# GNN residual-norm kernel: re-cut update periods near the end, an earlier penultimate update, and reordered count, update and residual matmuls

A Trainium2 kernel in Tile, reviewed for correctness before it was run.

## The reference

~~~python
import numpy as np
import jax
import jax.numpy as jnp
def _softmax(x, axis=-1):
    return jax.nn.softmax(x, axis=axis)
def _gelu(x):
    return jax.nn.gelu(x, approximate=True)
def _silu(x):
    return jax.nn.silu(x)
def _sigmoid(x):
    return jax.nn.sigmoid(x)
def _layernorm(x, axis=-1, eps=1e-05):
    m = jnp.mean(x, axis=axis, keepdims=True)
    v = jnp.var(x, axis=axis, keepdims=True)
    return (x - m) / jnp.sqrt(v + eps)
def _scatter_add(tgt, idx, src, axis=0):
    return tgt.at[idx].add(src)
def _segment_sum(src, seg, n):
    return jax.ops.segment_sum(src, seg, n)
kernel_name = 'mk_gnn_resnorm_d1_gnn_r8_f4eb6c'
def setup_inputs(seed: int=0):
    np.random.seed(seed)
    _w = jnp.asarray
    def _rec_inputs():
        import jax
        import jax.numpy as jnp
        _gk = jax.random.key(seed)
        x = -0.0005121 + 1.001 * jax.random.normal(jax.random.fold_in(_gk, 1), (12500, 64), jnp.float32)
        src = jax.random.randint(jax.random.fold_in(_gk, 2), (200000,), 0, 12500, jnp.int32)
        dst = jnp.minimum((12500 * jax.random.uniform(jax.random.fold_in(_gk, 3), (200000,)) ** 2.0).astype(jnp.int32), 99999)
        _o = jnp.argsort(dst, stable=True)
        src = src[_o]
        dst = dst[_o]
        edge_attr_32 = 0.000216709 + 1.00012 * jax.random.normal(jax.random.fold_in(_gk, 12), (200000, 32), jnp.float32)
        return (x, src, dst, edge_attr_32)
    x, src, dst, edge_attr_32 = _rec_inputs()
    def _L0_gnn_setup():
        import jax, jax.numpy as jnp
        import numpy as np
        N_NODES = 6250
        N_EDGES = 100000
        D_NODE = 64
        D_EDGE = 32
        D_HID = 128
        def _mlp(x, W1, b1, W2, b2):
            return jax.nn.relu(x @ W1 + b1) @ W2 + b2
        key = jax.random.key(seed)
        ks = jax.random.split(key, 12)
        inp = {'nodes': jax.random.normal(ks[0], (N_NODES, D_NODE), dtype=jnp.float32), 'row': jax.random.randint(ks[1], (N_EDGES,), 0, N_NODES, dtype=jnp.int32), 'col': jax.random.randint(ks[2], (N_EDGES,), 0, N_NODES, dtype=jnp.int32), 'edge_features': jax.random.normal(ks[3], (N_EDGES, D_EDGE), dtype=jnp.float32)}
        d_in_msg = 2 * D_NODE + D_EDGE
        inp['mW1'] = jax.random.normal(ks[4], (d_in_msg, D_HID), dtype=jnp.float32) / np.sqrt(d_in_msg)
        inp['mb1'] = jnp.zeros((D_HID,), dtype=jnp.float32)
        inp['mW2'] = jax.random.normal(ks[5], (D_HID, D_NODE), dtype=jnp.float32) / np.sqrt(D_HID)
        inp['mb2'] = jnp.zeros((D_NODE,), dtype=jnp.float32)
        d_in_upd = 2 * D_NODE
        inp['uW1'] = jax.random.normal(ks[6], (d_in_upd, D_HID), dtype=jnp.float32) / np.sqrt(d_in_upd)
        inp['ub1'] = jnp.zeros((D_HID,), dtype=jnp.float32)
        inp['uW2'] = jax.random.normal(ks[7], (D_HID, D_NODE), dtype=jnp.float32) / np.sqrt(D_HID)
        inp['ub2'] = jnp.zeros((D_NODE,), dtype=jnp.float32)
        return inp
    _L0_gnn_all = _L0_gnn_setup()
    _L0_gnn_in = {k: v for k, v in _L0_gnn_all.items() if k in ('mW1', 'mb1', 'mW2', 'mb2', 'uW1', 'ub1', 'uW2', 'ub2')}
    del _L0_gnn_all
    return {'x': x, 'src': src, 'dst': dst, 'edge_attr_32': edge_attr_32, 'L0_gnn_mW1': _L0_gnn_in['mW1'], 'L0_gnn_mb1': _L0_gnn_in['mb1'], 'L0_gnn_mW2': _L0_gnn_in['mW2'], 'L0_gnn_mb2': _L0_gnn_in['mb2'], 'L0_gnn_uW1': _L0_gnn_in['uW1'], 'L0_gnn_ub1': _L0_gnn_in['ub1'], 'L0_gnn_uW2': _L0_gnn_in['uW2'], 'L0_gnn_ub2': _L0_gnn_in['ub2']}
def reference(x, src, dst, edge_attr_32, L0_gnn_mW1, L0_gnn_mb1, L0_gnn_mW2, L0_gnn_mb2, L0_gnn_uW1, L0_gnn_ub1, L0_gnn_uW2, L0_gnn_ub2):
    import jax
    import jax.numpy as jnp
    def _L0_gnn_ref(nodes, row, col, edge_features, mW1, mb1, mW2, mb2, uW1, ub1, uW2, ub2):
        import jax, jax.numpy as jnp
        import numpy as np
        N_NODES = 6250
        N_EDGES = 100000
        D_NODE = 64
        D_EDGE = 32
        D_HID = 128
        def _mlp(x, W1, b1, W2, b2):
            return jax.nn.relu(x @ W1 + b1) @ W2 + b2
        msg_in = jnp.concatenate([nodes[row], nodes[col], edge_features], axis=-1)
        messages = _mlp(msg_in, mW1, mb1, mW2, mb2)
        aggregated = jax.ops.segment_sum(messages, col, num_segments=nodes.shape[0])
        upd_in = jnp.concatenate([nodes, aggregated], axis=-1)
        return _mlp(upd_in, uW1, ub1, uW2, ub2)
    x = _layernorm(x + _L0_gnn_ref(x, src, dst, edge_attr_32, L0_gnn_mW1, L0_gnn_mb1, L0_gnn_mW2, L0_gnn_mb2, L0_gnn_uW1, L0_gnn_ub1, L0_gnn_uW2, L0_gnn_ub2), axis=-1)
    return x
_drawn_inputs = setup_inputs
def setup_inputs(seed=0):
    import zlib
    import numpy as np
    out = dict(_drawn_inputs(seed))
    spreads = {'L0_gnn_mb1': (0.0, 0.1),
     'L0_gnn_mb2': (0.0, 0.1),
     'L0_gnn_ub1': (0.0, 0.311),
     'L0_gnn_ub2': (0.0, 0.1)}
    factors = {}
    for name, (base, spread) in spreads.items():
        noise = np.random.default_rng([zlib.crc32(name.encode()), seed]).standard_normal(out[name].shape)
        drawn = base * np.exp(spread * noise) if base else spread * noise
        out[name] = jnp.asarray(drawn.astype(out[name].dtype))
    for name, factor in factors.items():
        out[name] = (out[name] * factor).astype(out[name].dtype)
    return out
~~~

## The kernel before

This version passed the check below.

Parts that the change does not touch are left out, as marked.

~~~python
from contextlib import ExitStack
import numpy as np
import concourse.bass as bass
import concourse.tile as tile
from concourse import mybir
from concourse.masks import make_identity
from concourse._compat import with_exitstack
F32 = mybir.dt.float32
I32 = mybir.dt.int32
AF = mybir.ActivationFunctionType
ALU = mybir.AluOpType
AX = mybir.AxisListType
ET = mybir.EngineType
P = 128
N, D, DE, DH = 12500, 64, 32, 128
E = 200000
EPS = 1e-5
NB = -(-N // P)
NPAD = NB * P
NT = -(-E // P)
SUB = 6
SUP = 12
NSUP = -(-NT // SUP)
NTP = NSUP * SUP
EPAD = NTP * P
NSUB = -(-NT // SUB)
WIN = 32
TPP = -(-NTP // P)
EBULK = TPP * P * P
PADDST = -100000
PADWIN = 1000000
EK, SK = (0, P - DE), (DE, DE + WIN)
ROWB = 9
XG = 10
NCH = 8
HB = NCH // 2
EARLY = NCH * P
GE = 26
BS = 11
UB = 4
NCOL = (-(-N // P) + UB) * P
UN = 448
UW = UN + WIN
ONE = D - 1
LS = 8
def shared(g):
    return next((n for n in (12, 6, 4, 3, 2) if n * 2 * N * P * (g + 1) <= (WIN - 8) * E * NSUP), 1)
def opener(t):
    return t - t % SUP % shared(t // SUP)
def listed(s):
    return sorted({opener(t) for t in range(s * SUB, (s + 1) * SUB)})
LISTS = [t for s in range(NSUP * SUP // SUB) for t in (listed(s) + [listed(s)[-1]] * LS)[:LS]]
XCOLS = NB * P
XBASE = 8320
U8 = mybir.dt.uint8
YBASE = XBASE + 4 * XCOLS
FIRST, GAPS = 16, (3, 2)
COPIED = []
while FIRST + sum(GAPS) * (len(COPIED) // len(GAPS)) + sum(GAPS[:len(COPIED) % len(GAPS)]) < NSUB - 6:
    COPIED.append(FIRST + sum(GAPS) * (len(COPIED) // len(GAPS)) + sum(GAPS[:len(COPIED) % len(GAPS)]))
RNDS = -(-len(COPIED) // len(GAPS))
LAST = 4 * (N - 1)
ACTS, CHUNK = 64, 8
def updates():
    def node(s):
        return N * min(1.0, s * SUB * P / E) ** 2
    at = [0]
    for s in range(1, NSUB):
        if s > at[-1] and node(s + 1) - node(at[-1]) > UN - WIN:
            at.append(s)
    return at
UPD = updates()
UL = min(UB, -(-int(N * (1 - (UPD[-1] * SUB * P / E) ** 2) + WIN) // P)) * P
@with_exitstack
def gnn_kernel(ctx: ExitStack, tc: tile.TileContext, x1T, x, eT, e_rows, src, src_row, dst, dst_row, wlist, wrow, wnext, whalf,
               mW1, mb1, mW2, mb2, uW1, ub1, uW2, ub2, out):
    nc = tc.nc
    const = ctx.enter_context(tc.tile_pool(name="const", bufs=1))
    dram = ctx.enter_context(tc.tile_pool(name="dram", bufs=1, space=bass.MemoryType.DRAM))
    psum = ctx.enter_context(tc.tile_pool(name="psum", bufs=2, space=bass.MemoryType.PSUM))
    A = dram.tile([NPAD, DH], F32, name="tab_a")
    B = dram.tile([NPAD, DH], F32, name="tab_b")
    B0 = dram.tile([EARLY, DH], F32, name="tab_b0")
    BF = mybir.dt.bfloat16
    K = len(UPD)
    xtop = const.tile([P, XCOLS], F32, name="xtop")
    xbot = const.tile([P, XCOLS], F32, name="xbot")
    src_s = const.tile([P, NT], I32, name="src_s")
    wint = const.tile([1, len(LISTS)], I32, name="wint")
    past = const.tile([1, 1], F32, name="past")
    cols = const.tile([RNDS * len(GAPS), 2 * P], I32, name="cols")
    col_a = const.tile([RNDS * len(GAPS), P, 2], I32, name="col_a")
    w1b = const.tile([P, DH], F32, name="w1b")
    b1 = const.tile([P, DH], F32, name="b1")
    sums_s = [const.tile([P, UW], F32, name=f"sums_s{k}") for k in range(2)]
    xw = [const.tile([P, UB * P], F32, name=f"xw{k}") for k in range(2)]
    hT = const.tile([DH, UB * P], F32, name="hTu")
    rhs = [const.tile([P, SUP // 2, DH], F32, name=f"rhs{k}") for k in range(2)]
    operand = [const.tile([P, SUP // 2, P], F32, name=f"l{k}") for k in range(3)]
    w1a = const.tile([P, DH], F32, name="w1a")
    w2 = const.tile([DH, D], F32, name="w2")
    b2c = const.tile([D, 1], F32, name="b2c")
    u1a = const.tile([D, DH], F32, name="u1a")
    uz = const.tile([P, DH], F32, name="uz")
    ub1_s = const.tile([DH, 1], F32, name="ub1_s")
    u2 = const.tile([DH, D], F32, name="u2")
    ux = const.tile([P, D], F32, name="ux")
    w2u = const.tile([DH, DH], F32, name="w2u")
    ident = const.tile([P, P], F32, name="ident")
    eps = const.tile([P, 1], F32, name="eps")
    ones = const.tile([P, 1], F32, name="ones")
    slot_i = const.tile([P, WIN], I32, name="slot_i")
    pidx_i = const.tile([P, 1], I32, name="pidx_i")
    pidx = const.tile([P, 1], F32, name="pidx")
    one = const.tile([P, 1], BF, name="one")
    zero_b = const.tile([P, UW], BF, name="zero_b")
    cpool = ctx.enter_context(tc.tile_pool(name="cpsum", bufs=1, space=bass.MemoryType.PSUM))
    cps = cpool.tile([P, WIN + SUP], F32, name="cps")
    slot = cps[:, :WIN]
    drc = const.tile([P, NT], F32, name="drc")
    flag_i = const.tile([1, 1], I32, name="flag_i")
    usup = const.tile([1, K], I32, name="usup")
    ustep = const.tile([1, K], I32, name="ustep")
    woff = const.tile([1, len(LISTS)], I32, name="woff")
    wh = const.tile([P, NTP // 2], I32, name="wh")
    wa = const.tile([SUP, NSUP], I32, name="wa")
    wb = const.tile([SUP, NSUP], I32, name="wb")
    rows = ctx.enter_context(tc.tile_pool(name="rows", bufs=ROWB))
    xg = {}
    def frees(s):
        a = (XG + 1) // 2 + s - XG - ROWB
        return min(2 * a + 1, XG - 1) if a < (XG + 1) // 2 else XG + a - (XG + 1) // 2
    def tiles(s):
        return range(s * SUB, min((s + 1) * SUB, NT))
    def gathered_tiles(s):
        return tiles(s)[:SUB - 2 * (s in COPIED)]
    def gather(s):
        if s >= XG or s % 2 == 0:
            buf = rows.tile([P, SUB, DH], F32, name="xg")
        else:
            buf = xg[s - 1][0]
        if s < XG:
            a = buf.rearrange("p k (b d) -> p (k b) d", d=D)[:, s % 2 * SUB:(s % 2 + 1) * SUB, :]
        else:
            a = buf.rearrange("p (b k) d -> p k b d", b=2)
        for i, t in enumerate(gathered_tiles(s)):
            nc.gpsimd.indirect_dma_start(
                out=a[:, i, :] if s < XG else a[:, i // 2, i % 2, :], out_offset=None, in_=A[:, :] if s >= XG else x[:, :],
                in_offset=bass.IndirectOffsetOnAxis(ap=src_s[:, t:t + 1], axis=0))
        xg[s] = buf, a
    with tc.tile_pool(name="sup", bufs=2) as sup, tc.tile_pool(name="work", bufs=2) as work, tc.manual_schedule():
        L, S, SB, xs, hs, pcs, sums = {}, {}, {}, {}, {}, {}, {}
        pt = psum.tile([P, SUB // 2, P], F32, name="pt", tag="sums")
        def loadd(g):
# ... lines 155 to 161 left out
        def select(g, at=None):
# ... lines 163 to 173 left out
            s = sup.tile([P, SUP, WIN], F32, name="sel")
# ... lines 175 to 203 left out
        def transpose(s):
            a = xg.pop(s)[1]
            xt = work.tile([P, SUB // 2, P], F32, name="xt", bufs=1)
# ... lines 207 to 219 left out
        def portion(s, total, unit):
            rate, found = sum(GAPS) / len(GAPS), []
            begin = min(c - 2 - (j + 1) * rate for j, c in enumerate(COPIED[:len(GAPS)]))
            for j, c in enumerate(COPIED):
                lo, hi = (min(-(-int(total * (s + d - begin - j * rate) / rate * 16 + 0.5) // (16 * unit)) * unit, total) for d in (0, 1))
                lo = max(lo, 0)
                if lo < hi:
                    if c not in xc:
                        xc[c] = work.tile([P, P], F32, name="xc")
                    found.append((xc[c], j % len(GAPS) * RNDS + j // len(GAPS), lo, hi))
            return found
        def addresses(k, a, m, engine):
# ... lines 232 to 234 left out
            v = [w.with_bounds(min_val=base, max_val=base + LAST, guaranteed_mod_val=0, out_of_modulus=4)
                 for w, base in zip(v, (XBASE, YBASE) * (m - a))]
            return [(e, x8[:, bass.ds(v[2 * (e - a)] - XBASE, 4)], y8[:, bass.ds(v[2 * (e - a) + 1] - YBASE, 4)])
                    for e in range(a, m)]
        def share(todo, part, of):
            n = -(-len(todo) // of)
            todo = todo[part * n:part * n + n]
            while todo:
                o, k, a = todo[0]
                m = min(len([t for t in todo if t[1] == k]), CHUNK // 2)
                todo = todo[m:]
                yield o, k, a, a + 2 * m
# ... lines 247 to 258 left out
        def parts(n):
            if n == SUB:
                return [(slice(0, 2), SUB // 2)]
            return [(slice(b, b + 1), (n - b + 1) // 2) for b in range(2) if n > b]
        def edge_part(s):
            n = len(tiles(s))
            g, j = divmod(s, SUP // SUB)
            pc = psum.tile([P, 2, 4, DH], F32, name="pc")[:, :, :SUB // 2]
            for i in range(n):
                k, b = divmod(i, 2)
                q, m = 64 * b, j * SUB // 2 + k
                w = m if shared(g) == 1 else (j * SUB + i) // shared(g)
                copied = s in COPIED and i >= SUB - 2
                nc.tensor.matmul(pc[:, b, k, :], L[g][q:q + 64, m, :], rhs[g % 2][q:q + 64, w, :],
                                 start=s >= XG or k == 0, stop=s >= XG and not copied)
                if copied:
                    nc.tensor.matmul(pc[:, b, k, :], xc[s][q:q + 64], w1a[q:q + 64], start=False, stop=True)
            pcs[s] = pc
        def node_part(s):
            n = len(tiles(s))
            pc = pcs.pop(s)
            h = work.tile([P, 2, SUB // 2, DH], F32, name="h")
            if s < XG:
                xt = xs.pop(s)
                for i in range(n):
                    k, b = divmod(i, 2)
                    q = 64 * b
                    nc.tensor.matmul(pc[:, b, k, :], xt[q:q + 64, k, :], w1a[q:q + 64], start=False,
                                     stop=i + 2 >= n)
                nc.scalar.activation(h, pc, AF.Relu)
            else:
                a = xg.pop(s)[0].rearrange("p (b k) f -> p b k f", b=2)
                if s in COPIED:
                    m = SUB // 2 - 1
                    nc.vector.tensor_tensor(h[:, :, :m], pc[:, :, :m], a[:, :, :m], op=ALU.add)
                    nc.scalar.activation(h[:, :, :m], h[:, :, :m], AF.Relu)
                    nc.scalar.activation(h[:, :, m:], pc[:, :, m:], AF.Relu)
                for b, m in parts(n) if s not in COPIED else []:
                    nc.vector.tensor_tensor(h[:, b, :m], pc[:, b, :m], a[:, b, :m], op=ALU.add)
                    nc.scalar.activation(h[:, b, :m], h[:, b, :m], AF.Relu)
            hs[s] = h
        def opened(u):
            ps = psum.tile([DH, UW], F32, name="sums")
            pn = psum.tile([1, UW], F32, name="cnt", bufs=1)
            nc.tensor.matmul(ps, zero_b[:, :P], zero_b, start=True, stop=False)
            sums[u] = ps, pn
        def collect(s):
            n = len(tiles(s))
            g, j = divmod(s, SUP // SUB)
            k0 = j * SUB
            u = period[s]
            ends = s == NSUB - 1 or period[s + 1] != u
            if s == 0 or period[s - 1] != u:
                opened(u)
            ps, pn = sums[u]
            h = hs.pop(s)
            at = [t for t in listed(s) if t < NT]
            _, ws = nc.values_load_multi_w_load_instructions(
                woff[0:1, s * LS:s * LS + len(at)], engines=[ET.PE], min_val=0, max_val=UW - WIN,
                skip_runtime_bounds_check_because="they are limited to this")
            ws = [ws[at.index(opener(t))] for t in tiles(s)]
            for i in range(n):
                nc.tensor.matmul(ps[:, bass.ds(ws[i], WIN)], h[:, i % 2, i // 2, :], S[g][:, k0 + i, :],
                                 start=False, stop=ends and i == n - 1)
            if s == 0 or period[s - 1] != u:
                nc.tensor.matmul(pn, zero_b[:, 0:1], zero_b, start=True, stop=False)
            for i in range(n):
                nc.tensor.matmul(pn[:, bass.ds(ws[i], WIN)], one, SB[g][:, k0 + i, :, 1], start=False,
                                 stop=ends and i == n - 1)
        def carry(u):
            d = nc.values_load(ustep[0:1, u:u + 1], engines=[ET.PE], min_val=0, max_val=UW - WIN,
                               skip_runtime_bounds_check_because="they are limited to this")
            ps, pn = sums[u]
            nc.tensor.matmul(ps[:, :WIN], ident, sums_s[(u - 1) % 2][:, bass.ds(d, WIN)], start=False, stop=False)
            nc.tensor.matmul(pn[:, :WIN], ident[:, 0:1], xw[(u - 1) % 2][:, bass.ds(d, WIN)], start=False, stop=False)
        def close(u):
            ps, pn = sums.pop(u)
            nc.scalar.copy(sums_s[u % 2], ps)
            nc.scalar.copy(xw[u % 2][0:1, :UW], pn)
        us = {}
        def width(u):
            return UN if u + 1 < K else UL
        def blocks(u):
            return UB if u + 1 < K else UL // P
        def columns(u):
            n0 = nc.values_load(usup[0:1, u:u + 1], engines=[ET.SP], min_val=0, max_val=N - 1,
                                skip_runtime_bounds_check_because="destinations are node numbers")
            nc.sync.dma_start(xw[u % 2][ONE:, :width(u)], x1T[:, bass.ds(n0, width(u))])
            us[u] = n0
        def update(u):
            n = width(u)
            pu = psum.tile([DH, UN], F32, name="pu", tag="pc")[:, :n]
            nc.tensor.matmul(pu, w2u, sums_s[u % 2][:, :n], start=True, stop=False)
            nc.tensor.matmul(pu, uz, xw[u % 2][:, :n], start=False, stop=True)
            pus[u] = pu
        def activated(u):
            nc.scalar.activation(hT[:, :width(u)], pus.pop(u), AF.Relu, bias=ub1_s)
        pus = {}
        def residual(u):
            py = psum.tile([P, UB, D], F32, name="py", tag="pc")
            for i in range(blocks(u)):
                nc.tensor.matmul(py[:, i], xw[u % 2][:, i * P:(i + 1) * P], ux, start=True, stop=False)
                nc.tensor.matmul(py[:, i], hT[:, i * P:(i + 1) * P], u2, start=False, stop=True)
            ys[u] = py
        def evacuate(u):
            y = work.tile([P, UB, D], F32, name="y")
            nc.scalar.copy(y, ys[u])
            ys[u] = y
        def statistics(u):
            st = work.tile([P, UB, nc.vector.BN_STATS_DIM], F32, name="st")
            mv = work.tile([P, UB, nc.vector.BN_AGGR_DIM], F32, name="mv")
            for i in range(blocks(u)):
                nc.vector.bn_stats(out=st[:, i], in_=ys[u][:, i])
            for i in range(blocks(u)):
                nc.vector.bn_aggr(out=mv[:, i], in_=st[:, i])
            mvs[u] = mv
        def deviation(u):
            sd = work.tile([P, UB], F32, name="sd")
            nc.scalar.activation(sd[:, :blocks(u)], mvs[u][:, :blocks(u), 1], AF.Sqrt, bias=eps)
            sds[u] = sd
        def norm(u):
            y, mv, sd = ys.pop(u), mvs.pop(u), sds.pop(u)
            rs = work.tile([P, UB], F32, name="rs")
            nc.vector.reciprocal(rs[:, :blocks(u)], sd[:, :blocks(u)])
            o = work.tile([P, UB, D], F32, name="y") if u + 1 == K else y
            for i in range(blocks(u)):
                nc.vector.tensor_scalar(o[:, i], y[:, i], mv[:, i, 0:1], rs[:, i:i + 1],
                                        op0=ALU.subtract, op1=ALU.mult)
            us[u] = (us[u], o)
        ys, mvs, sds = {}, {}, {}
        def store(u):
            n0, o = us.pop(u)
            nc.sync.dma_start(out[bass.ds(n0, blocks(u) * P), :].rearrange("(c p) d -> p c d", p=P), o[:, :blocks(u)])
        WCH = 1024
        def relative(a, b):
            wbc = work.tile([P, WCH], I32, name="wbc", tag="tb")
            nc.sync.dma_start(dst_s[:, a:b], dst[:, a:b])
            nc.sync.dma_start(wbc[:, :b - a], wrow[:, a:b].broadcast_to([P, b - a]))
            nc.vector.tensor_tensor(drc[:, a:b], dst_s[:, a:b], wbc[:, :b - a], op=ALU.subtract)
        def halves(a, b):
            for h in range(2):
                nc.sync.dma_start(wh[64 * h:64 * h + 64, a:b], whalf[h:h + 1, a:b].broadcast_to([64, b - a]))
        Av, Bv, B0v = (t.rearrange("(c p) f -> p c f", p=P) for t in (A, B, B0))
        full = NB // NCH * NCH * P
        xfull, yfull = (v[:, :full].rearrange("d (c i n) -> d c i n", i=NCH, n=P) for v in (xtop, xbot))
        xchunks = x1T[1:, :full].rearrange("d (c i n) -> d c i n", i=NCH, n=P)
        def spread(c):
            n = min(NCH, NB - c)
            return [(h, min(HB, n - HB * h)) for h in range(2) if n > HB * h]
        def columns_of(h, a, b, queue):
            m = min(b, NB // NCH)
            if m > a:
                queue.dma_start((yfull if h else xfull)[64 * h:64 * h + 64, a:m, HB * h:HB * h + HB],
                                xchunks[:, a:m, HB * h:HB * h + HB])
            if b > m and not h:
                queue.dma_start(xtop[:D, m * NCH * P:], x1T[1:, m * NCH * P:XCOLS])
        def others(a, b):
            nc.sync.dma_start(xfull[:D, a:b, HB:], xchunks[:, a:b, HB:])
            nc.sync.dma_start(yfull[D:, a:b, :HB], xchunks[:, a:b, :HB])
            if b == NB // NCH:
                nc.sync.dma_start(xbot[D:, full:], x1T[1:, full:XCOLS])
        def zeros(i, n):
            w = XCOLS // n
            nc.vector.memset(xtop[D:, i * w:(i + 1) * w], 0.0)
            nc.vector.memset(xbot[:D, i * w:(i + 1) * w], 0.0)
        def products(c, w):
            pb = psum.tile([P, 2, HB, DH], F32, name="pb", tag="pc")
            for i in range(HB):
                for h, m in spread(c):
                    if i < m:
                        nc.tensor.matmul(pb[:, h, i, :], (xbot if h else xtop)[64 * h:64 * h + 64, (c + HB * h + i) * P:(c + HB * h + i + 1) * P],
                                         w[64 * h:64 * h + 64], start=True, stop=True)
            return pb, work.tile([P, 2, HB, DH], F32, name="tb")
        def chunk_a(c):
            pb, tb = products(c, w1a)
            for h, m in spread(c):
                if h:
                    nc.vector.tensor_copy(tb[:, h, :m], pb[:, h, :m])
                else:
                    nc.scalar.copy(tb[:, h, :m], pb[:, h, :m])
            n = min(NCH, NB - c)
            nc.scalar.dma_start(Av[:, c:c + n, :], tb.rearrange("p h i f -> p (h i) f")[:, :n])
        def chunk_b(c, into):
            pb, tb = products(c, w1b)
            n = min(NCH, NB - c)
            pf, tf = (t.rearrange("p h i f -> p (h i) f")[:, :n] for t in (pb, tb))
            nc.vector.tensor_tensor(tf, pf, b1.unsqueeze(1).broadcast_to([P, n, DH]), op=ALU.add)
            for v in into:
                nc.sync.dma_start(v[:, c:c + n, :], tf)
        def offsets():
# ... lines 449 to 452 left out
            while k < K:
                end = UPD[k + 1:] + [NSUB]
                d = end[0] - UPD[k]
                n = 1
                while k + n < K and k and end[n] - UPD[k + n] == d:
                    n += 1
                if k:
                    nc.vector.tensor_copy(usup[:, k:k + n], wv[:, UPD[k]:UPD[k] + (n - 1) * d + 1:d, 0])
                w, o = (v[:, UPD[k]:UPD[k] + n * d].rearrange("o (n d) t -> o n (d t)", n=n) for v in (wv, ov))
                nc.vector.tensor_tensor(o, w, usup[:, k:k + n].unsqueeze(2).broadcast_to([1, n, d * LS]),
                                        op=ALU.subtract)
                k += n
            nc.vector.tensor_tensor(ustep[:, 1:], usup[:, 1:], usup[:, :-1], op=ALU.subtract)
            for v in (woff[:, :NSUB * LS], ustep[:, 1:]):
                nc.vector.tensor_scalar(v, v, 0.0, float(UW - WIN), op0=ALU.max, op1=ALU.min)
        dst_s = drc.bitcast(I32)
        nc.scalar.dma_start(src_s[:, :64], src[:, :64])
# ... lines 470 to 474 left out
        nc.scalar.dma_start(src_s[:, 64:], src[:, 64:])
        make_identity(nc, ident)
        nc.gpsimd.iota(slot_i, pattern=[[1, WIN]], base=0, channel_multiplier=0)
        nc.gpsimd.iota(pidx_i, pattern=[[0, 1]], base=-SK[0], channel_multiplier=1)
        nc.gpsimd.iota(pidx_i[64:], pattern=[[0, 1]], base=64 - SK[1], channel_multiplier=1)
# ... lines 480 to 484 left out
        nc.vector.memset(zero_b, 0.0)
        for t in (*xw, hT):
            nc.vector.memset(t, 0.0)
        nc.sync.dma_start(b1, mb1.rearrange("(o f) -> o f", o=1).broadcast_to([P, DH]))
        for h in range(2):
            nc.sync.dma_start(w1b[64 * h:64 * h + D], mW1[D:2 * D, :])
# ... lines 491 to 494 left out
        for r in rhs:
            for o in EK:
                nc.sync.dma_start(r[o:o + DE], mW1[2 * D:, :].unsqueeze(1).broadcast_to([DE, SUP // 2, DH]))
        for k, c in enumerate(range(0, NB, NCH)):
            chunk_a(c)
            if k == 0:
                chunk_b(0, [B0v, Bv])
            if k == 2:
                w0 = wint[:, :GE * SUP // SUB * LS]
                nc.vector.tensor_scalar(past, w0[:, GE * SUP // SUB * LS - 1:], float(EARLY - WIN), None, op0=ALU.is_gt)
                nc.vector.tensor_scalar(w0, w0, float(EARLY - WIN), None, op0=ALU.min)
                windows(0)
                windows(1)
# ... lines 508 to 515 left out
        def rest(s):
            if 3 <= s < 9 and s % 2:
                others((s - 3) // 2 * 4, (s - 3) // 2 * 4 + 4)
            if 3 <= s < 11:
# ... lines 520 to 527 left out
            elif s == BS:
# ... lines 529 to 532 left out
                nc.scalar.dma_start(b2c, mb2.rearrange("(f o) -> f o", o=1))
                nc.vector.memset(uz[:D], 0.0)
                nc.vector.memset(ux[:D], 0.0)
                nc.vector.memset(eps, EPS)
                nc.vector.memset(ones, 1.0)
                nc.vector.tensor_copy(ux[D:], ident[D:, D:])
                nc.scalar.dma_start(uz[D:], uW1[0:D, :])
                nc.scalar.dma_start(ux[ONE:ONE + 1], ub2.rearrange("(o f) -> o f", o=1))
                nc.scalar.dma_start(ub1_s, ub1.rearrange("(f o) -> f o", o=1))
                nc.scalar.dma_start(u2, uW2)
            elif s == BS + 2:
                weights()
                checks()
        def weights():
            pw = psum.tile([D, DH], F32, name="pw", tag="pc")
            nc.tensor.transpose(pw, w2, ident)
            w2T = work.tile([D, DH], F32, name="w2T", bufs=1)
            nc.vector.tensor_copy(w2T, pw)
            pw2 = psum.tile([DH, DH], F32, name="pw2", tag="pc")
            nc.tensor.matmul(pw2, w2T, u1a, start=True, stop=True)
            nc.vector.tensor_copy(w2u, pw2)
            pw3 = psum.tile([1, DH], F32, name="pw3", tag="pc")
            nc.tensor.matmul(pw3, b2c, u1a, start=True, stop=True)
            nc.vector.tensor_copy(uz[0:1, :], pw3)
        def checks():
            mm = work.tile([P, 4], F32, name="mm", bufs=1)
            r = E - (NT - 1) * P
            nc.vector.tensor_reduce(mm[:, 0:1], drc, AX.X, ALU.max)
            nc.vector.tensor_reduce(mm[:, 1:2], drc[:, :NT - 1], AX.X, ALU.min)
            nc.vector.tensor_tensor(mm[:r, 1:2], mm[:r, 1:2], drc[:r, NT - 1:], op=ALU.min)
            back = work.tile([SUP, NSUP], F32, name="back", bufs=1)
            nc.vector.tensor_tensor(back, wb, wa, op=ALU.is_lt)
            nc.vector.memset(mm[:, 2:3], 0.0)
            nc.vector.tensor_reduce(mm[:SUP, 2:3], back, AX.X, ALU.add)
            nc.vector.tensor_scalar(mm[:, 0:1], mm[:, 0:1], float(WIN - 1), None, op0=ALU.is_gt)
            nc.vector.tensor_scalar(mm[:, 1:2], mm[:, 1:2], 0.0, None, op0=ALU.is_lt)
            nc.vector.tensor_reduce(mm[:, 3:4], mm[:, 0:3], AX.X, ALU.add)
            pf = psum.tile([1, 1], F32, name="pf", tag="pc")
            nc.tensor.matmul(pf, mm[:, 3:4], ones, start=True, stop=True)
            uf = work.tile([1, K + 1], F32, name="uf", bufs=1)
            nc.vector.tensor_copy(uf[:, :K], usup)
            nc.vector.memset(uf[:, K:], float(N))
            gap = work.tile([1, K + 1], F32, name="gap", bufs=1)
            nc.vector.tensor_tensor(gap[:, :K], uf[:, 1:], uf[:, :-1], op=ALU.subtract)
            nc.vector.tensor_scalar(gap[:, :K - 1], gap[:, :K - 1], float(UN), None, op0=ALU.is_gt)
            nc.vector.tensor_scalar(gap[:, K - 1:K], gap[:, K - 1:K], float(min(UN, UL)), None, op0=ALU.is_gt)
            nc.vector.tensor_copy(gap[:, K:], past)
            bad = work.tile([1, 1], F32, name="bad", bufs=1)
            nc.vector.tensor_reduce(bad, gap, AX.X, ALU.add)
            nc.vector.tensor_tensor(flag_i, pf, bad, op=ALU.add)
        due = {(UPD[u + 1] if u + 1 < K else NSUB) + 1: u for u in range(K)}
        last = NSUB + 1
        period = [max(u for u in range(K) if UPD[u] <= s) for s in range(NSUB)]
        transpose(0)
        edge_part(0)
        gathered = XG
        chunks = list(range(NCH, NB, NCH))
        for s in range(last + 2):
            g, j = divmod(s, SUP // SUB)
            while gathered < NSUB and frees(gathered) < s:
                gather(gathered)
                gathered += 1
            tail = due.get(s - 1) == K - 1
            def earlier(n):
                return next((u for d, u in due.items() if u + 1 < K and s - d == n - (u + 2 == K and n > 2)), None)
            if tail:
                norm(K - 1)
            if s + 2 < NSUB:
                windows(s + 2)
            if s < NSUB:
                node_part(s)
                joined(s, 0, 3 if j == 0 and g + 1 < NSUP else 2)
            for stage, n in ((evacuate, 2), (statistics, 3), (deviation, 4), (norm, 5)):
                if earlier(n) is not None:
                    stage(earlier(n))
            if 1 <= s <= NSUB:
                collect(s - 1)
            if s + 1 in due:
                close(due[s + 1])
            if j == 0 and g + 1 < NSUP:
                select(g + 1, s)
                load(g + 1)
                counts(g + 1)
            if j == 1 and g + 2 < NSUP:
                loadd(g + 2)
            if chunks and s >= BS and chunks[0] < NCH + NB * (s + 1 - BS) / (SUP // SUB * (GE - 1) - BS):
                chunk_b(chunks.pop(0), [Bv])
            if s in due and due[s] + 1 < K:
                carry(due[s] + 1)
            if s in due:
                update(due[s])
            if s + 1 < NSUB:
                if s + 1 < XG:
                    transpose(s + 1)
                edge_part(s + 1)
            if earlier(1) is not None:
                residual(earlier(1))
            if due.get(s) == K - 1:
                activated(K - 1)
                residual(K - 1)
                statistics(K - 1)
                deviation(K - 1)
            if s + 2 in due:
                columns(due[s + 2])
            rest(s)
            joined(s, 2 if j == 0 and g + 1 < NSUP else 1, 3 if j == 0 and g + 1 < NSUP else 2)
            singly(s, 0, 1)
            if s in due and due[s] + 1 < K:
                activated(due[s])
            if tail:
                store(K - 1)
            if earlier(5) is not None:
                store(earlier(5))
    flag = nc.values_load(flag_i[0:1, 0:1], min_val=0, max_val=2 * EBULK,
                          skip_runtime_bounds_check_because="a count of edges")
    with tc.If(flag > 0), tc.tile_pool(name="gen", bufs=1) as up:
        b2 = up.tile([P, D], F32, name="b2")
        nc.sync.dma_start(b2, mb2.rearrange("(o f) -> o f", o=1).broadcast_to([P, D]))
        ub2_s = up.tile([P, D], F32, name="ub2_s")
        nc.sync.dma_start(ub2_s, ub2.rearrange("(o f) -> o f", o=1).broadcast_to([P, D]))
        u1 = up.tile([P, DH], F32, name="u1")
        nc.sync.dma_start(u1[:D], uW1[D:2 * D, :])
        nc.sync.dma_start(u1[D:], uW1[0:D, :])
        agg = dram.tile([NPAD + P, D], F32, name="agg")
        ZCH = 11
        zero = up.tile([P, ZCH * D], F32, name="zero")
# ... lines 659 to 661 left out
        wab = up.tile([P, DH], F32, name="wab")
        nc.sync.dma_start(wab, mW1[:2 * D, :])
        we = up.tile([DE, DH], F32, name="we")
        nc.sync.dma_start(we, mW1[2 * D:, :])
        down_i = up.tile([P, P], I32, name="down_i")
        nc.gpsimd.iota(down_i, pattern=[[-1, P]], base=P, channel_multiplier=0)
        down = up.tile([P, P], F32, name="down")
        nc.vector.tensor_copy(down, down_i)
        part_i = up.tile([P, 1], I32, name="part_i")
        nc.gpsimd.iota(part_i, pattern=[[0, 1]], base=NPAD, channel_multiplier=1)
        spare = up.tile([P, 1], F32, name="spare")
        nc.vector.tensor_copy(spare, part_i)
        first = up.tile([P, 1], F32, name="first")
        nc.vector.tensor_scalar(first, spare, -1.0, float(NPAD + P), op0=ALU.mult, op1=ALU.add)
        with tc.For_i(0, NT, 1) as t:
            ix = up.tile([P, 2], I32, name="ix")
            nc.sync.dma_start(ix[:, 0:1], src[:, bass.ds(t, 1)])
            nc.sync.dma_start(ix[:, 1:2], dst[:, bass.ds(t, 1)])
            di = up.tile([P, P], I32, name="di")
            nc.sync.dma_start(di, dst_row[:, bass.ds(t * P, P)].broadcast_to([P, P]))
            er = up.tile([P, DE], F32, name="er")
            nc.sync.dma_start(er, e_rows[bass.ds(t * P, P), :])
            real = up.tile([P, 1], F32, name="real")
            nc.vector.tensor_scalar(real, ix[:, 1:2], 0.0, None, op0=ALU.is_ge)
            safe = up.tile([P, 1], F32, name="safe")
            nc.vector.tensor_scalar(safe, ix[:, 1:2], 0.0, None, op0=ALU.max)
            di2 = up.tile([P, 1], I32, name="di2")
            nc.vector.tensor_copy(di2, safe)
            rows = up.tile([P, 2, D], F32, name="rows")
            for k, i in ((0, ix[:, 0:1]), (1, di2[:, 0:1])):
                nc.gpsimd.indirect_dma_start(out=rows[:, k, :], out_offset=None, in_=x[:, :],
                                             in_offset=bass.IndirectOffsetOnAxis(ap=i, axis=0))
            px = psum.tile([P, P], F32, name="px", tag="sums")
            nc.tensor.transpose(px, rows.rearrange("p k d -> p (k d)"), ident)
            xx = up.tile([P, P], F32, name="xx")
            nc.vector.tensor_copy(xx, px)
            pe = psum.tile([DE, P], F32, name="pe", tag="sums")
            nc.tensor.transpose(pe, er, ident)
            ee = up.tile([DE, P], F32, name="ee")
            nc.vector.tensor_copy(ee, pe)
            pc = psum.tile([P, DH], F32, name="pcg", tag="pc")
            nc.tensor.matmul(pc, xx, wab, start=True, stop=False)
            nc.tensor.matmul(pc, ee, we, start=False, stop=True)
            hb = up.tile([P, DH], F32, name="hb")
            nc.vector.tensor_tensor(hb, pc, b1, op=ALU.add)
            h = up.tile([P, DH], F32, name="hg")
            nc.scalar.activation(h, hb, AF.Relu)
            sel = up.tile([P, P], F32, name="selg")
            nc.vector.tensor_tensor(sel, di, ix[:, 1:2].broadcast_to([P, P]), op=ALU.is_equal)
            wd = up.tile([P, P], F32, name="wd")
            nc.vector.tensor_tensor(wd, sel, down, op=ALU.mult)
            m = up.tile([P, 1], F32, name="m")
            nc.vector.tensor_reduce(m, wd, AX.X, ALU.max)
            lead = up.tile([P, 1], F32, name="lead")
            nc.vector.tensor_tensor(lead, m, first, op=ALU.is_equal)
            nc.vector.tensor_tensor(lead, lead, real, op=ALU.mult)
            row = up.tile([P, 1], F32, name="row")
            nc.vector.tensor_tensor(row, safe, spare, op=ALU.subtract)
            nc.vector.tensor_tensor(row, row, lead, op=ALU.mult)
            io = up.tile([P, 1], I32, name="io")
            nc.vector.tensor_tensor(io, row, spare, op=ALU.add)
            ph = psum.tile([P, P], F32, name="phg", tag="cnt", bufs=1)
            nc.tensor.matmul(ph, h, sel, start=True, stop=True)
            mT = up.tile([P, P], F32, name="mT")
            nc.scalar.copy(mT, ph)
            po = psum.tile([P, D], F32, name="po", tag="sums")
            nc.tensor.matmul(po, sel, b2, start=True, stop=False)
            nc.tensor.matmul(po, mT, w2, start=False, stop=True)
            msg = up.tile([P, D], F32, name="msg")
# ... lines 731 to 734 left out
        with tc.For_i(0, NB, 1) as c:
            ax = up.tile([P, 2, D], F32, name="ax")
            nc.sync.dma_start(ax[:, 0, :], agg[bass.ds(c * P, P), :])
            nc.sync.dma_start(ax[:, 1, :], x[bass.ds(c * P, P), :])
            pa = psum.tile([P, P], F32, name="pa", tag="sums")
            nc.tensor.transpose(pa, ax.rearrange("p k d -> p (k d)"), ident)
            aT = up.tile([P, P], F32, name="aT")
            nc.vector.tensor_copy(aT, pa)
            ph = psum.tile([DH, P], F32, name="phu", tag="pc")
            nc.tensor.matmul(ph, u1, aT, start=True, stop=True)
            hT = up.tile([DH, P], F32, name="hT")
            nc.scalar.activation(hT, ph, AF.Relu, bias=ub1_s)
            pu = psum.tile([P, D], F32, name="pug", tag="sums")
            nc.tensor.matmul(pu, hT, u2, start=True, stop=True)
            y = up.tile([P, D], F32, name="y")
            nc.vector.tensor_tensor(y, ax[:, 1], pu, op=ALU.add)
            nc.vector.tensor_tensor(y, y, ub2_s, op=ALU.add)
            st = up.tile([P, nc.vector.BN_STATS_DIM], F32, name="st")
            nc.vector.bn_stats(out=st, in_=y)
            mv = up.tile([P, nc.vector.BN_AGGR_DIM], F32, name="mv")
            nc.vector.bn_aggr(out=mv, in_=st)
            sd = up.tile([P, 1], F32, name="sd")
            nc.scalar.activation(sd, mv[:, 1:2], AF.Sqrt, bias=eps)
            rs = up.tile([P, 1], F32, name="rs")
            nc.vector.reciprocal(rs, sd)
            o = up.tile([P, D], F32, name="o")
            nc.vector.tensor_scalar(o, y, mv[:, 0:1], rs, op0=ALU.subtract, op1=ALU.mult)
            nc.sync.dma_start(out[bass.ds(c * P, P), :], o)
def kernel(x, src, dst, edge_attr_32, L0_gnn_mW1, L0_gnn_mb1, L0_gnn_mW2, L0_gnn_mb2,
# ... lines 764 to 797 left out
    args = [nc.dram_tensor(k, v.shape, mybir.dt.from_np(v.dtype), kind="ExternalInput").ap()
            for k, v in arrays.items()]
    args.append(nc.dram_tensor("out_0", (NCOL, D), F32, kind="ExternalOutput").ap())
# ... lines 801 to 805 left out
~~~

## The change

The change shortens the kernel's tail. Update periods near the end are re-cut so that the last one spans only two subtiles, and its width is rounded to 64 columns instead of 128. The penultimate update is pulled forward and runs as two blocks, with its output block in the `sums` PSUM tag. Matmuls that do not need the latest evacuation are issued first, and the zero fill of `xtop` and `xbot` moves from VectorE to ScalarE.

~~~diff
--- before.py
+++ after.py
@@ -67,11 +67,13 @@
     at = [0]
     for s in range(1, NSUB):
         if s > at[-1] and node(s + 1) - node(at[-1]) > UN - WIN:
             at.append(s)
-    return at
+    at = [a for a in at if a < NSUB - 32]
+    steps = -(-(NSUB - 2 - at[-1]) // 4)
+    return at + [at[-1] + -(-(NSUB - 2 - at[-1]) * (i + 1) // steps) for i in range(steps)]
 UPD = updates()
-UL = min(UB, -(-int(N * (1 - (UPD[-1] * SUB * P / E) ** 2) + WIN) // P)) * P
+UL = min(UB * P, -(-int(N * (1 - (UPD[-1] * SUB * P / E) ** 2) + WIN) // 64) * 64)
 @with_exitstack
 def gnn_kernel(ctx: ExitStack, tc: tile.TileContext, x1T, x, eT, e_rows, src, src_row, dst, dst_row, wlist, wrow, wnext, whalf,
                mW1, mb1, mW2, mb2, uW1, ub1, uW2, ub2, out):
     nc = tc.nc
@@ -316,50 +318,51 @@
             _, ws = nc.values_load_multi_w_load_instructions(
                 woff[0:1, s * LS:s * LS + len(at)], engines=[ET.PE], min_val=0, max_val=UW - WIN,
                 skip_runtime_bounds_check_because="they are limited to this")
             ws = [ws[at.index(opener(t))] for t in tiles(s)]
-            for i in range(n):
-                nc.tensor.matmul(ps[:, bass.ds(ws[i], WIN)], h[:, i % 2, i // 2, :], S[g][:, k0 + i, :],
-                                 start=False, stop=ends and i == n - 1)
             if s == 0 or period[s - 1] != u:
                 nc.tensor.matmul(pn, zero_b[:, 0:1], zero_b, start=True, stop=False)
             for i in range(n):
                 nc.tensor.matmul(pn[:, bass.ds(ws[i], WIN)], one, SB[g][:, k0 + i, :, 1], start=False,
                                  stop=ends and i == n - 1)
+            for i in range(n):
+                nc.tensor.matmul(ps[:, bass.ds(ws[i], WIN)], h[:, i % 2, i // 2, :], S[g][:, k0 + i, :],
+                                 start=False, stop=ends and i == n - 1)
         def carry(u):
             d = nc.values_load(ustep[0:1, u:u + 1], engines=[ET.PE], min_val=0, max_val=UW - WIN,
                                skip_runtime_bounds_check_because="they are limited to this")
             ps, pn = sums[u]
             nc.tensor.matmul(ps[:, :WIN], ident, sums_s[(u - 1) % 2][:, bass.ds(d, WIN)], start=False, stop=False)
             nc.tensor.matmul(pn[:, :WIN], ident[:, 0:1], xw[(u - 1) % 2][:, bass.ds(d, WIN)], start=False, stop=False)
         def close(u):
             ps, pn = sums.pop(u)
+            nc.scalar.copy(xw[u % 2][0:1, :UW], pn)
             nc.scalar.copy(sums_s[u % 2], ps)
-            nc.scalar.copy(xw[u % 2][0:1, :UW], pn)
         us = {}
         def width(u):
             return UN if u + 1 < K else UL
         def blocks(u):
-            return UB if u + 1 < K else UL // P
+            return UB if u + 1 < K else -(-UL // P)
         def columns(u):
             n0 = nc.values_load(usup[0:1, u:u + 1], engines=[ET.SP], min_val=0, max_val=N - 1,
                                 skip_runtime_bounds_check_because="destinations are node numbers")
             nc.sync.dma_start(xw[u % 2][ONE:, :width(u)], x1T[:, bass.ds(n0, width(u))])
             us[u] = n0
         def update(u):
             n = width(u)
             pu = psum.tile([DH, UN], F32, name="pu", tag="pc")[:, :n]
-            nc.tensor.matmul(pu, w2u, sums_s[u % 2][:, :n], start=True, stop=False)
-            nc.tensor.matmul(pu, uz, xw[u % 2][:, :n], start=False, stop=True)
+            nc.tensor.matmul(pu, uz, xw[u % 2][:, :n], start=True, stop=False)
+            nc.tensor.matmul(pu, w2u, sums_s[u % 2][:, :n], start=False, stop=True)
             pus[u] = pu
         def activated(u):
             nc.scalar.activation(hT[:, :width(u)], pus.pop(u), AF.Relu, bias=ub1_s)
         pus = {}
         def residual(u):
-            py = psum.tile([P, UB, D], F32, name="py", tag="pc")
+            py = psum.tile([P, UB, D], F32, name="py", tag="sums" if u + 2 == K else "pc")
             for i in range(blocks(u)):
-                nc.tensor.matmul(py[:, i], xw[u % 2][:, i * P:(i + 1) * P], ux, start=True, stop=False)
-                nc.tensor.matmul(py[:, i], hT[:, i * P:(i + 1) * P], u2, start=False, stop=True)
+                nc.tensor.matmul(py[:, i], xw[u % 2][:, i * P:(i + 1) * P], ux, start=i == 0, stop=False)
+            for i in range(blocks(u)):
+                nc.tensor.matmul(py[:, i], hT[:, i * P:(i + 1) * P], u2, start=False, stop=i + 1 == blocks(u))
             ys[u] = py
         def evacuate(u):
             y = work.tile([P, UB, D], F32, name="y")
             nc.scalar.copy(y, ys[u])
@@ -418,10 +421,10 @@
             if b == NB // NCH:
                 nc.sync.dma_start(xbot[D:, full:], x1T[1:, full:XCOLS])
         def zeros(i, n):
             w = XCOLS // n
-            nc.vector.memset(xtop[D:, i * w:(i + 1) * w], 0.0)
-            nc.vector.memset(xbot[:D, i * w:(i + 1) * w], 0.0)
+            for t in (xtop[D:], xbot[:D]):
+                nc.scalar.activation(t[:, i * w:(i + 1) * w], ident[:D, 0:1].broadcast_to([D, w]), AF.Copy, scale=0.0)
         def products(c, w):
             pb = psum.tile([P, 2, HB, DH], F32, name="pb", tag="pc")
             for i in range(HB):
                 for h, m in spread(c):
@@ -593,22 +596,29 @@
                 gather(gathered)
                 gathered += 1
             tail = due.get(s - 1) == K - 1
             def earlier(n):
-                return next((u for d, u in due.items() if u + 1 < K and s - d == n - (u + 2 == K and n > 2)), None)
+                return next((u for d, u in due.items() if u + 2 < K and s - d == n), None)
             if tail:
                 norm(K - 1)
             if s + 2 < NSUB:
                 windows(s + 2)
+            if s == UPD[K - 1]:
+                collect(s - 1)
+                for stage in (close, update, activated, residual, evacuate):
+                    stage(K - 2)
+            if s == UPD[K - 1] + 1:
+                for stage in (statistics, deviation, norm, store):
+                    stage(K - 2)
             if s < NSUB:
                 node_part(s)
                 joined(s, 0, 3 if j == 0 and g + 1 < NSUP else 2)
             for stage, n in ((evacuate, 2), (statistics, 3), (deviation, 4), (norm, 5)):
                 if earlier(n) is not None:
                     stage(earlier(n))
-            if 1 <= s <= NSUB:
+            if 1 <= s <= NSUB and s != UPD[K - 1]:
                 collect(s - 1)
-            if s + 1 in due:
+            if s + 1 in due and s != UPD[K - 1]:
                 close(due[s + 1])
             if j == 0 and g + 1 < NSUP:
                 select(g + 1, s)
                 load(g + 1)
@@ -618,9 +628,9 @@
             if chunks and s >= BS and chunks[0] < NCH + NB * (s + 1 - BS) / (SUP // SUB * (GE - 1) - BS):
                 chunk_b(chunks.pop(0), [Bv])
             if s in due and due[s] + 1 < K:
                 carry(due[s] + 1)
-            if s in due:
+            if s in due and due[s] + 2 != K:
                 update(due[s])
             if s + 1 < NSUB:
                 if s + 1 < XG:
                     transpose(s + 1)
@@ -636,9 +646,9 @@
                 columns(due[s + 2])
             rest(s)
             joined(s, 2 if j == 0 and g + 1 < NSUP else 1, 3 if j == 0 and g + 1 < NSUP else 2)
             singly(s, 0, 1)
-            if s in due and due[s] + 1 < K:
+            if s in due and due[s] + 2 < K:
                 activated(due[s])
             if tail:
                 store(K - 1)
             if earlier(5) is not None:
~~~

## The check

The check is the build for the chip, then a run in the instruction-level simulator with its race detector on. The run must end, and the outputs must be finite and agree with the reference within bounds. The ways it can end:

A. it passes
B. a data race: two accesses to the same memory (SBUF, PSUM or DRAM) that nothing orders, a PSUM bank conflict among them
C. a semaphore race: a wait that different increments can meet, or an increment or clear that is not ordered with a wait and can change what the wait sees
D. deadlock or hang: instructions wait on each other for ever, whether the build finds the cycle, the simulator stops, or the run times out
E. NaN or inf turns up in an output or on the way
F. wrong values: finite, but they differ from the reference by more than the check allows
G. a read of memory that was never written or still holds another tile's data, or an access out of bounds
H. the build refuses the kernel: no space, an operand or instruction that the hardware rules do not allow, or a check of the builder such as low-precision accumulation
I. the chip stops the program with an error

## The review, before the run

**Periods.** NT = 1563, NSUB = 261, and `node(s)` = 0.18432·s². The old list ends 225, 229, …, 253, 257. The filter `a < NSUB - 32` keeps entries up to 225, and `steps` = ceil(34/4) = 9. The new tail is 229, 233, 237, 241, 244, 248, 252, 256, 259, so K = 34.
- The widest late period is 252 to 256, about 375 nodes, under UN.
- The last period holds about 136 nodes. UL = 192 and `blocks(K-1)` = 2, so the fallback flag should stay 0.
- The equal-stride grouping in `offsets` still divides (runs of 4, 1, 3, 1, 1).

**Schedule of the last three updates.** `due` is 257 for K-3, 260 for K-2 and 262 for K-1.
- K-3 uses the normal pipeline, since `u + 2 < K` holds. Residual runs at s=258, evacuate at 259, statistics at 260, deviation at 261, norm and store at 262.
- K-2 uses the new blocks. Collect through evacuate run at s=259; statistics through `store` run at s=260.
- K-1 stores at s=263.

**Least trusted place: order of the overlapping stores into `out`.** `store` writes `blocks(u) * P` rows, which is 512 for every update but the last. Rows past a period's own nodes are incomplete and rely on a later store to replace them.
- K-3 starts near node 11705 and writes to about 12217. K-2 starts near 12080 and owns nodes up to about 12364.
- K-2's store is issued at s=260 and K-3's at s=262, so K-3 overwrites rows 12080 to 12217.
- Columns 375 to 448 of K-3 lack most or all of their aggregated messages. Columns 448 to 512 of `hT` and of the x rows of `xw` are still zero from the memset, so those 64 rows are written as zeros.
- K-1 covers only 12364 to 12620 and repairs none of this.
- The old code had K-3 at 259, K-2 at 262 and K-1 at 263, which was in order. Here about 138 rows end finite and wrong, 64 of them zero where layer-normed values of order one belong.

**Second suspicion: tag `pc`, two slots.** At the top of s=259, `update(K-2)` asks for `pu`.
- pc(259) is held until `node_part(259)`, and py(K-3) until `evacuate(K-3)`. Both come later in the code, and this sits under `manual_schedule`.
- A strict whole-program order leaves no slot, and the build would report a deadlock.
- With order kept only per engine there is no cycle. 259 is not in `COPIED` and has six tiles, so one VectorE add releases pc(259). Nothing ahead of that add on VectorE waits on `pu`.
- The source shown does not settle which order applies.

**Checked and found safe.**
- `sums` tag: ps(K-2) is closed before py(K-2) is written. K-1 opens at s=260, after the evacuation.
- `cnt` has one slot; it is closed before the next `opened` in every period.
- `hT`: residual(K-3) at s=258 precedes activated(K-2) at s=259.
- `xw` and `sums_s` alternate by parity. `columns(K-2)` runs at s=258 and `columns(K-1)` at s=260, after their earlier readers.
- `carry(K-1)` runs at s=260, after `collect(259)` opens the group and before `collect(260)` ends it.
- Skips: `close`, `update`, `activated` and `collect(258)` each run once for K-2.
- `y`, `st`, `mv`, `sd` and `rs`: at most two are live.
- `residual` sets `start` only for i == 0. The Trainium skill's page "PSUM — Partial Sum Buffer" says this clears the whole bank's written bits, so later blocks overwrite first and then accumulate. `edge_part` already relies on this for s < XG.
- `update` only swaps the order of two summands.
- K-1's second block reads stale but finite columns 192 to 256; they map to rows past N.
- `zeros` multiplies identity entries by 0.0, which is finite, and covers the same regions as the memsets.
- SBUF: K grows by one, and `xtop` stays first in its pool.

If the program builds, the store order alone gives wrong rows. The rival outcome is a slot deadlock at build.

A 3%, B 3%, C 1%, D 32%, E 1%, F 56%, G 2%, H 2%, I 0%

Forecast: F

## The result

The version gave wrong values.

~~~text
output 0 (12500, 64): relative error 1.017e-01 (under 2e-2 is asked for); farthest at (12102, 7): -3.4501395225524902 for 0.8418101072311401
~~~

## The repair

A later version passed the same check. Against the failing version:

~~~diff
--- before.py
+++ after.py
@@ -591,24 +591,26 @@
         gathered = XG
         chunks = list(range(NCH, NB, NCH))
         for s in range(last + 2):
             g, j = divmod(s, SUP // SUB)
             while gathered < NSUB and frees(gathered) < s:
                 gather(gathered)
                 gathered += 1
             tail = due.get(s - 1) == K - 1
             def earlier(n):
-                return next((u for d, u in due.items() if u + 2 < K and s - d == n), None)
+                return next((u for d, u in due.items() if u + 2 < K and s - d == n and (n < 2 or u + 3 < K)), None)
             if tail:
                 norm(K - 1)
             if s + 2 < NSUB:
                 windows(s + 2)
             if s == UPD[K - 1]:
+                for stage in (evacuate, statistics, deviation, norm, store):
+                    stage(K - 3)
                 collect(s - 1)
                 for stage in (close, update, activated, residual, evacuate):
                     stage(K - 2)
             if s == UPD[K - 1] + 1:
                 for stage in (statistics, deviation, norm, store):
                     stage(K - 2)
             if s < NSUB:
                 node_part(s)
                 joined(s, 0, 3 if j == 0 and g + 1 < NSUP else 2)
~~~

## Which parts matter

Each of these was run through the same check:

- only the part of the repair at lines 600 to 600 (from `return next((u for d, u in due.items() if u + 2 < K and s - d == n), N`) of the failing version: produced NaN or inf ("output 0 (12500, 64): relative error nan (under 2e-2 is asked for); farthest at (11846, 0): nan for -1.4195386171340942; 14208 of 800000 elements are not finite")

## Why

**The fault.** `store` writes whole blocks, `out[bass.ds(n0, blocks(u) * P), :]`. Every update but the last therefore writes 512 rows, although a re-cut period owns at most about 375. The surplus rows are provisional and are correct only if the next update's store comes later. The change reversed that order for one pair of updates.

**Trip numbers.** The new `updates()` ends 252, 256, 259, with K = 34, so `due` is 257 for K-3, 260 for K-2 and 262 for K-1.
- K-3 still satisfies `u + 2 < K`. It takes the ordinary pipeline: `residual` in trip 258, `evacuate` in 259, and `norm` and `store` in 262.
- K-2 goes through the new blocks. `if s == UPD[K - 1]:` runs in trip 259, and `if s == UPD[K - 1] + 1:` runs `store` in trip 260.
- K-1 stores in trip 263.

So K-3's rows are written after K-2's and replace K-2's first rows. K-1 starts near row 12364 and mends none of them.

**The reported element.** K-3 starts near 11705, so its 512 rows reach about 12217, while K-2 starts near 12070. Row 12102 lies in that overlap.
- In K-3 it is near column 400, below `width(u)` = 448. It was computed from `x` and the update network, but K-3's edges end before subtile 256. It lacks all or most of its messages, which fits a finite -3.45 for 0.84.
- Columns 448 to 512 of `hT` and of the `x` rows of `xw` remain zero from the memset, so 64 more rows come out as zeros.

If the relative error is a ratio of norms, 0.1017² × 12500 is about 129 row-equivalents. That is consistent with 64 zeroed rows plus some 70 to 85 partly computed ones.

**The repair.** Both parts are needed.
- `and (n < 2 or u + 3 < K)` takes K-3 out of the late stages but keeps its `residual` in trip 258.
- The new loop over `(evacuate, statistics, deviation, norm, store)` on `K - 3` runs at the top of trip 259, before K-2's block.

The stores then run K-4 in trip 258, K-3 in 259, K-2 in 260 and K-1 in 263, in ascending order. This cures the fault.

**What the partial run shows.** With line 600 alone, K-3 is never stored. The 14208 non-finite elements are 222 rows. Row 11846 fits the end of K-4's 512 rows, so K-2 would start at 12068 if the missing rows are contiguous. This confirms that only K-3 writes there.

The second part alone was not run. By the code, `earlier(2)` would call `evacuate(K-3)` again after `norm` had popped `ys`, which is a Python error.

**Unrelated or not settled.**
- The swapped matmul orders, the `start=i == 0` grouping in `residual`, the ScalarE `zeros` and the new `UL` all stay in the passing version.
- The repair also evacuates py(K-3) before `update(K-2)` takes a `pc` slot. The failing version built and ran to the end, so that slot was not the fault.
- The exact number of wrong rows is not shown.

## On a chip

The chip would give the same wrong rows: both stores target the same DRAM rows of `out`, and with the code order enforced K-3's incomplete rows land last. Nothing in the mechanism is special to the simulator. This rests on the code and the simulator's values; no chip run is shown.

## The review in hindsight

The review was right, and on the cause as well as the letter. The deciding step was to set the range each `store` writes (512 rows) beside the range K-3's period owns (about 375), and then to list the store trips: "K-2's store is issued at s=260 and K-3's at s=262". Its predicted overlap, rows 12080 to 12217, contains the reported row 12102. It also separated partly computed columns from zeroed ones, and the nonzero -3.45 falls on the right side of that split.

The weaker point was the 32% on a slot deadlock. Its own argument that a per-engine order leaves no cycle turned out to match the run, since the version built and finished. The review could not settle which order `tc.manual_schedule()` applies, and it said so.

## What to carry to other kernels

When a store writes more rows than its step owns, the order of the stores is part of the result: list the trip in which each store is issued and check that the owner of every overlapped row writes last, and that something makes its store wait for the earlier one, since by the Trainium skill's page "DMA: Bandwidth & Descriptors" a shared queue does not order two DMAs. A change that pulls one stage of a pipeline forward must be checked against the neighbours that stay on the old schedule. A race detector need not help here, since two ordered writes in the wrong order gave finite wrong values with no race reported.
